# A change to a kernel

A Trainium2 kernel in raw Bass. Each change is traced through the code before it is run; then its result is given, and at the end why.

## The inputs

From the reference program:

~~~python
kernel_name = 'mk_xattn_ffn_d2_seqx_r8_8733a9'
~~~

The reference program's inputs, by name, type and shape:

~~~text
x: float32 [8, 128, 128]
ctx_1024: float32 [8, 128, 128]
L0_xattn_wqg: float32 [128]
L0_xattn_bqg: float32 [128]
L0_xattn_wkg: float32 [128]
L0_xattn_bkg: float32 [128]
L0_xattn_wvg: float32 [128]
L0_xattn_bvg: float32 [128]
L0_xattn_wql: float32 [128]
L0_xattn_bql: float32 [128]
L0_xattn_wkl: float32 [128]
L0_xattn_bkl: float32 [128]
L0_xattn_wvl: float32 [128]
L0_xattn_bvl: float32 [128]
L0_xattn_wp: float32 [128]
L0_xattn_bp: float32 [128]
L0_ffn_sim_matrix: float32 [128, 16]
L0_ffn_gates: float32 [16]
L0_ffn_q_proj: float32 [16, 128, 64]
L0_ffn_k_proj: float32 [16, 128, 64]
L0_ffn_v_proj: float32 [16, 128, 64]
L0_ffn_o_proj: float32 [16, 64, 128]
L1_xattn_Wk: float32 [128, 128]
L1_xattn_bk: float32 [128]
L1_xattn_Wq: float32 [128, 128]
L1_xattn_bq: float32 [128]
L1_xattn_Wc: float32 [128, 128]
L1_xattn_bc: float32 [128]
L1_ffn_Wg: float32 [128, 8]
L1_ffn_W1: float32 [8, 128, 176]
L1_ffn_W2: float32 [8, 128, 176]
L1_ffn_W3: float32 [8, 176, 128]
L1_ffn_Ws1: float32 [128, 352]
L1_ffn_Ws2: float32 [128, 352]
L1_ffn_Ws3: float32 [352, 128]
~~~

## The kernel

This version passes the check below. Parts that the changes do not touch are left out, as marked.

~~~python
from contextlib import ExitStack
import concourse.bass as bass
from concourse import mybir
F32 = mybir.dt.float32
F32R = mybir.dt.float32r
BF16 = mybir.dt.bfloat16
I32 = mybir.dt.int32
ALU = mybir.AluOpType
ACT = mybir.ActivationFunctionType
AX = mybir.AxisListType
NB = 8
T = 128
C = 128
H0, D0 = 4, 32
E0, HD = 16, 64
H1, D1 = 16, 8
E1, HID = 8, 176
HS = 2 * HID
HALF = NB // 2
EPS = 1e-5
NEG = -1e30
RUP = HS + E1 * HID
NSHARED = -(-HS // 128)
NROUTED = E1 * HID // 128
NCH = NSHARED + NROUTED
S0_SCALE = C ** -0.5
A_SCALE = HD ** -0.5
S1_SCALE = D1 ** -0.5
Q3 = 4 * NB + 2
F4 = Q3 + 4 * NB + 4
LAST = F4 + 2 * NCH + 3
WQG, BQG, WQL, BQL, WVG, BVG, WVL, BVL, WP = range(9)
R_BP, R_BC, R_BK, R_BQ = range(4)
def bc(ap, axis, n):
    a = ap.unsqueeze(axis)
    shape = list(a.shape)
    shape[axis] = n
    return a.to_broadcast(shape)
def diag(tile, start):
    a = tile.rearrange("p h c -> p (h c)")
    return bass.AP(a.tensor, a.offset + start, [list(a.ap[0]), [128 + D1, 8], [1, D1]])
def build(nc, x_d, ctx_d, ctxT_d, cols_d, rows_d, kv_d, wattn_d, wqkv_d, wo_d, wa_d, wb_d, wdn_d, wg_d, out_d):
    with ExitStack() as ctx:
        def sb(name, shape, dt=F32):
            return ctx.enter_context(nc.sbuf_tensor(name, shape, dt))
        def sem(name):
            return ctx.enter_context(nc.semaphore(name))
        xr = sb("xr", [T, NB, C])
        cx = sb("cx", [T, NB, C])
        cxT = sb("cxT", [C, NB * T])
# ... lines 51 to 55 left out
        kv = sb("kv", [C, 4, D0])
        wattn = sb("wattn", [C, 3, C])
        wqkv = sb("wqkv", [C, E0, 3 * HD])
        wo = sb("wo", [2 * HD, E0 // 2, C])
# ... lines 60 to 131 left out
        ry = sb("ry", [64, 2, T])
        yT = sb("yT", [C, 2, T])
        vT = exT[:, :, :].rearrange("p a n -> p (a n)").rearrange("p (v n) -> p v n", v=2)
        bd = ex[:, :, :].rearrange("p a n -> p (a n)").rearrange("p (v b n) -> p v b n", v=2, b=NB)
# ... lines 136 to 140 left out
        PB = [ctx.enter_context(nc.psum_tensor(f"bank{i}", [128, 512], F32)) for i in range(8)]
# ... lines 142 to 157 left out
        k1_used = sem("k1_used"); s_used = sem("s_used"); x1_ready = sem("x1_ready"); lg_used = sem("lg_used")
        x2_ready = sem("x2_ready"); kp_used = sem("kp_used"); x3_ready = sem("x3_ready"); xbc_ready = sem("xbc_ready")
        nmx_ready = sem("nmx_ready"); mixw_ready = sem("mixw_ready");
        k1_ready = sem("k1_ready"); sim2_ready = sem("sim2_ready"); simsum_ready = sem("simsum_ready")
        ssq_ready = sem("ssq_ready"); simr_ready = sem("simr_ready"); simn_ready = sem("simn_ready")
        egate_ready = sem("egate_ready"); vT_ready = sem("vT_ready")
        xn1_ready = sem("xn1_ready"); s_ready = sem("s_ready"); sc_ready = sem("sc_ready"); sce_ready = sem("sce_ready")
        bd_ready = sem("bd_ready"); att_ready = sem("att_ready")
        xn2_ready = sem("xn2_ready"); xn2T_ps = sem("xn2T_ps"); xn2T_ready = sem("xn2T_ready")
        lg_ps = sem("lg_ps"); gin_ready = sem("gin_ready"); gex_ready = sem("gex_ready")
        parts_ready = sem("parts_ready"); rwT_ps = sem("rwT_ps"); rwT_ready = sem("rwT_ready")
        rb_ready = sem("rb_ready"); hm_ready = sem("hm_ready"); qkv_done = sem("qkv_done")
        qk_ready = sem("qk_ready"); qkT_ps = sem("qkT_ps"); qkT_ready = sem("qkT_ready")
        s2_ps = sem("s2_ps"); s2_ready = sem("s2_ready"); p2_ready = sem("p2_ready"); pn_ready = sem("pn_ready")
        pT2_ps = sem("pT2_ps"); pT2_ready = sem("pT2_ready"); aT_ps = sem("aT_ps"); aT_ready = sem("aT_ready")
        mix_ready = sem("mix_ready"); o_ready = sem("o_ready")
        kp_ready = sem("kp_ready"); ksp_ready = sem("ksp_ready"); ksT_ps = sem("ksT_ps"); ks_ready = sem("ks_ready")
        xn3_ready = sem("xn3_ready"); xn3T_ps = sem("xn3T_ps"); xn3T_ready = sem("xn3T_ready")
        qp_ready = sem("qp_ready"); qsp_ready = sem("qsp_ready"); qsT_ps = sem("qsT_ps"); qs_ready = sem("qs_ready")
        km_ready = sem("km_ready"); vm_ready = sem("vm_ready")
        s3_ready = sem("s3_ready"); mx3_ready = sem("mx3_ready"); ex_ready = sem("ex_ready")
        exT_ps = sem("exT_ps"); exT_ready = sem("exT_ready"); pv_done = sem("pv_done")
        yT_ready = sem("yT_ready"); c_ready = sem("c_ready")
        xn4_ready = sem("xn4_ready"); xn4T_ps = sem("xn4T_ps"); xn4T_ready = sem("xn4T_ready")
        rt_ps = sem("rt_ps"); rt_used = sem("rt_used"); rin_ready = sem("rin_ready"); rex_ready = sem("rex_ready")
        wparts_ready = sem("wparts_ready"); wT_ps = sem("wT_ps"); wT_ready = sem("wT_ready")
        up_ready = sem("up_ready"); gated_ready = sem("gated_ready"); prod_ready = sem("prod_ready")
        hid_ready = sem("hid_ready"); down_done = sem("down_done");
        out_ready = sem("out_ready"); stored = sem("stored")
        def bs(hf):
            return slice(HALF * hf, HALF * hf + HALF)
        def head_rows(h):
            return slice(D0 * h, D0 * h + D0)
        def chunk_start(ch):
            return 128 * ch if ch < NSHARED else HS + 128 * (ch - NSHARED)
        def chunk_rows(ch):
            return chunk_start(ch + 1) - chunk_start(ch) if ch + 1 != NSHARED else HS - chunk_start(ch)
        def is_routed(k):
            return k % NCH >= NSHARED
        def n_routed(k):
            return NROUTED * (k // NCH) + max(k % NCH + 1 - NSHARED, 0)
        def routed_chunk(r):
            return (r - 1) // NROUTED * NCH + NSHARED + (r - 1) % NROUTED
        def tail(hf):
            return Q3 + 4 * (HALF * hf + HALF - 1) + (13 if hf else 15)
        def score_bank(u):
            return (0, 2, 7)[u % 3]
        def query_bank(b):
            return 7 if b < HALF else 6
        def pv_bank(b):
            return 4 if b % 2 == 0 else 5
        def router_bank(hf):
            return 5 if hf else 6
        def weights_in(hf):
            return tail(hf) + (6 if hf else 4)
        def b_read(eng, k):
            if is_routed(k):
                eng.wait_ge(prod_ready, n_routed(k))
            else:
                eng.wait_ge(hid_ready, k + 1)
        block = ctx.enter_context(nc.Block())
        @block.sync
        def _(sp):
            sp.dma_start(xr[:, bs(0), :], x_d[:, bs(0), :]).then_inc(ld_x[0], 16)
            sp.dma_start(colsim[:, :], cols_d).then_inc(ld_vec, 16)
            sp.dma_start(rowv[:, :], rows_d.partition_broadcast(128)).then_inc(ld_vec, 16)
            sp.dma_start(cx[:, bs(0), :], ctx_d[:, bs(0), :]).then_inc(ld_ctx[0], 16)
            sp.dma_start(xr[:, bs(1), :], x_d[:, bs(1), :]).then_inc(ld_x[1], 16)
            sp.dma_start(cx[:, bs(1), :], ctx_d[:, bs(1), :]).then_inc(ld_ctx[1], 16)
            sp.dma_start(cxT[:, :], ctxT_d).then_inc(ld_ctxT, 16)
            sp.dma_start(wqkv[:, :, :], wqkv_d).then_inc(ld_qkv, 16)
            sp.dma_start(wattn[:, :, :], wattn_d).then_inc(ld_attn, 16)
            sp.dma_start(wo[:, :, :], wo_d).then_inc(ld_o, 16)
            sp.dma_start(wa[:, :], wa_d).then_inc(ld_up, 16)
            sp.dma_start(wb[:, :], wb_d).then_inc(ld_up, 16)
            sp.dma_start(wg[:, :], wg_d).then_inc(ld_up, 16)
            short = NSHARED - 1
            sp.dma_start(wdn[:, 0:short, :], wdn_d[0:short * 128, :].rearrange("(k p) c -> p k c", p=128)).then_inc(ld_dn, 16)
            sp.dma_start(wdn[0:chunk_rows(short), short, :], wdn_d[short * 128:HS, :]).then_inc(ld_dn, 16)
            sp.dma_start(wdn[:, NSHARED:NCH, :], wdn_d[HS:RUP, :].rearrange("(k p) c -> p k c", p=128)).then_inc(ld_dn, 16)
            for hf in range(2):
                sp.wait_ge(out_ready, hf + 1)
                sp.dma_start(out_d[:, bs(hf), :], xr[:, bs(hf), :]).then_inc(stored, 16)
            sp.wait_ge(stored, 32)
        @block.gpsimd
        def _(pool):
            steps = [0]
            def link(ins):
                steps[0] += 1
                ins.then_inc(pool_step, 1)
                pool.wait_ge(pool_step, steps[0])
# ... lines 249 to 253 left out
            def power(dst, src, signal):
                nc.gpsimd.tensor_tensor(dst, src, m16[:, 0:src.shape[1]], ALU.pow).then_inc(signal, 1)
            def rstd_of(n, k, b0, b1):
                pool.wait_ge(ve_ready, n)
                power(rstd[:, k, b0:b1], ve[:, k, b0:b1], rstd_ready)
# ... lines 259 to 265 left out
            for hf in range(2):
                pool.wait_ge(xn1_ready, hf + 1)
                nc.gpsimd.tensor_tensor(xr[:, bs(hf), :], xr[:, bs(hf), :], bc(rows[:, R_BP, :], 1, HALF), ALU.add).then_inc(xbp_ready, 1)
            nc.gpsimd.memset(parts[:, :, :], 0.0).then_inc(zeroed, 1)
            for hf in range(2):
# ... lines 271 to 282 left out
            def fill_vm(b):
                if b >= 2:
                    pool.wait_ge(pv_done, 4 * (b - 1))
                for g in range(2):
                    ins = nc.gpsimd.tensor_copy(diag(vm[:, b % 2, 8 * g:8 * g + 8, :], 0),
                                                cx[:, b, 64 * g:64 * g + 64].rearrange("p (h i) -> p h i", i=D1))
                ins.then_inc(vm_ready, 1)
            def mask_k(b):
                pool.wait_ge(ks_ready, b + 1)
                if b >= 2:
                    pool.wait_ge(s3_ready, 4 * (b - 1))
                for g in range(4):
                    ins = nc.gpsimd.tensor_tensor(km[:, b % 2, g, :, :], bc(ks[:, b, g, :].bitcast(F32), 1, 4),
                                                  bc(hmask[:, :], 2, T), ALU.mult)
                ins.then_inc(km_ready, 1)
            def add_bc(b):
                pool.wait_ge(xn3_ready, b + 1)
                nc.gpsimd.tensor_tensor(xr[:, b, :], xr[:, b, :], rows[:, R_BC, :], ALU.add).then_inc(xbc_ready, 1)
            pool.wait_ge(ld_ctx[0], 16)
            pool.wait_ge(ld_ctx[1], 16)
# ... lines 303 to 318 left out
        def _(act):
# ... lines 320 to 342 left out
            def take_qkv(b):
                act.wait_ge(qkv_done, 4 * b + 4)
                if b >= 2:
                    act.wait_ge(aT_ps, b - 1)
                bank = PB[0 if b % 2 == 0 else 2]
                nc.scalar.activation(qk[:, b % 2, :], bank[:, 0:2 * HD], ACT.Copy)
                nc.scalar.activation(v2[:, b % 2, :, :], bc(bank[:, 2 * HD:3 * HD], 1, 2), ACT.Copy).then_inc(qk_ready, 1)
            def take_qkT(b):
                act.wait_ge(qkT_ps, b + 1)
                if b >= 2:
                    act.wait_ge(s2_ps, b - 1)
                nc.scalar.activation(qkT[:, b % 2, :, :].rearrange("p a t -> p (a t)"), PB[1][0:HD, 0:2 * T], ACT.Copy).then_inc(qkT_ready, 1)
            def exp2(b):
                act.wait_ge(s2_ready, b + 1)
                act.wait_ge(nmx_ready, b + 1)
                if b >= 2:
                    act.wait_ge(pT2_ps, b - 1)
                nc.scalar.activation(pn[:, b % 2, :], s2[:, b % 2, :], ACT.Exp, bias=nmx2[:, b:b + 1], scale=A_SCALE,
                                     accum_out=den2[:, b:b + 1]).then_inc(p2_ready, 1)
            def take_pT(b):
                act.wait_ge(pT2_ps, b + 1)
                if b >= 2:
                    act.wait_ge(aT_ps, b - 1)
                nc.scalar.activation(pT2[:, b % 2, :], PB[3][:, 0:T], ACT.Copy).then_inc(pT2_ready, 1)
            def take_aT(b):
                act.wait_ge(aT_ps, b + 1)
                if b >= 2:
                    act.wait_ge(mix_ready, 2 * (b - 1))
                nc.scalar.activation(aT[:, b % 2, :], PB[3][:, 0:T], ACT.Copy).then_inc(aT_ready, 1)
            def take_ks(b):
                act.wait_ge(ksT_ps, b + 1)
                nc.scalar.activation(ks[:, b, :, :].rearrange("p g t -> p (g t)"), PB[1][:, :], ACT.Copy).then_inc(ks_ready, 1)
            def take_xn3T(b):
                act.wait_ge(xn3T_ps, b + 1)
                if b >= 1:
                    act.wait_ge(qp_ready, b)
                nc.scalar.activation(xn3T[:, :], PB[query_bank(b)][:, 0:T], ACT.Copy).then_inc(xn3T_ready, 1)
            def take_qs(b):
                act.wait_ge(qsT_ps, b + 1)
                nc.scalar.activation(qs[:, b, :, :].rearrange("p g t -> p (g t)"), PB[query_bank(b)][:, :], ACT.Copy).then_inc(qs_ready, 1)
            def exp3(u):
                act.wait_ge(mx3_ready, u + 1)
                if u >= 4:
                    act.wait_ge(exT_ps, u - 3)
                for j in range(4):
                    last = nc.scalar.activation(ex[:, u % 4, T * j:T * j + T], PB[score_bank(u)][:, T * j:T * j + T],
                                                ACT.Exp, bias=mx3[:, u % 8, j:j + 1])
                last.then_inc(ex_ready, 1)
            def take_exT(v):
                act.wait_ge(exT_ps, v + 1)
                if v >= 4:
                    act.wait_ge(pv_done, v - 3)
                nc.scalar.activation(exT[:, v % 4, :], PB[1 if v % 2 == 0 else 3][:, :], ACT.Copy).then_inc(exT_ready, 1)
            def take_xn4T(hf):
                act.wait_ge(xn4T_ps, hf + 1)
                nc.scalar.activation(xn4T[:, 512 * hf:512 * hf + 512], PB[router_bank(hf)][:, :], ACT.Copy).then_inc(xn4T_ready, 1)
            def router_exp(hf):
                act.wait_ge(rin_ready, hf + 1)
                nc.scalar.activation(gex[:, 0:HALF, 0:E1], gin[:, 0:HALF, 0:E1], ACT.Exp).then_inc(rex_ready, 1)
            def take_wT(hf):
                act.wait_ge(wT_ps, hf + 1)
                nc.scalar.activation(wT[:, 512 * hf:512 * hf + 512], PB[router_bank(hf)][:, 0:256].bitcast(BF16), ACT.Copy).then_inc(wT_ready, 1)
            def silu(k):
                act.wait_ge(up_ready, k + 1)
                if k >= 2:
                    b_read(act, k - 2)
                n = chunk_rows(k % NCH)
                nc.scalar.activation(gated[0:n, k % 2, :], PB[0 if k % 2 == 0 else 2][0:n, :], ACT.Silu).then_inc(gated_ready, 1)
            for s in range(LAST):
                for b in range(NB):
# ... lines 413 to 426 left out
                    if s == 4 * b + 19:
                        take_qs(b)
                if 0 <= s - Q3 - 3 < 4 * NB:
                    take_exT(s - Q3 - 3)
                if 0 <= s - Q3 < 4 * NB:
                    exp3(s - Q3)
                for hf in range(2):
                    if s == tail(hf):
                        take_xn4T(hf)
                    if s == tail(hf) + 2:
                        router_exp(hf)
                    if s == weights_in(hf):
# ... lines 439 to 442 left out
        def _(dve):
            steps = [0]
            def link(ins):
                steps[0] += 1
                ins.then_inc(dve_step, 1)
                dve.wait_ge(dve_step, steps[0])
            V = nc.vector
            def stats(k, b0, b1):
                for b in range(b0, b1):
                    ins = V.bn_stats(st[:, k, b, :], xr[:, b, :])
                link(ins)
                for b in range(b0, b1):
                    ins = V.bn_aggr(mv[:, k, b, :], st[:, k, b, :])
                link(ins)
                V.tensor_scalar(ve[:, k, b0:b1], mv[:, k, b0:b1, 1], EPS, None, ALU.add).then_inc(ve_ready, 1)
            def normalise(dst, k, b0, b1, n, signal):
                dve.wait_ge(rstd_ready, n)
                for b in range(b0, b1):
                    ins = V.tensor_scalar(dst[:, b, :], xr[:, b, :], mv[:, k, b, 0:1], rstd[:, k, b:b + 1],
                                          ALU.subtract, ALU.mult)
                ins.then_inc(signal, 1)
            def first_of_max(f, l, vi, ti, e, n, w):
                link(V.tensor_reduce(gv[:, vi, 0:n], l, AX.X, ALU.max))
                link(V.tensor_tensor(ga[:, 0:n, 0:e], l, bc(gv[:, vi, 0:n], 2, e), ALU.is_equal))
                link(V.tensor_tensor(ga[:, 0:n, 0:e], ga[:, 0:n, 0:e], bc(w, 1, n), ALU.mult))
                link(V.tensor_reduce(gv[:, ti, 0:n], ga[:, 0:n, 0:e], AX.X, ALU.max))
                link(V.tensor_tensor(f, ga[:, 0:n, 0:e], bc(gv[:, ti, 0:n], 2, e), ALU.is_equal))
            def two_best(e, n):
                l, a, b = lg[:, 0:n, 0:e], f1[:, 0:n, 0:e], f2[:, 0:n, 0:e]
                w = order[:, E0 - e:E0]
                first_of_max(a, l, 0, 1, e, n, w)
                link(V.scalar_tensor_tensor(out=gin[:, 0:n, 0:e], in0=a, scalar=-1e30, in1=l, op0=ALU.mult, op1=ALU.add))
                first_of_max(b, gin[:, 0:n, 0:e], 2, 3, e, n, w)
                link(V.tensor_tensor(f1[:, 0:n, 0:e], a, b, ALU.add))
            def weigh(e, n, mask, into, b0):
                p = rw[:, 0:n, 0:e]
                link(V.tensor_tensor(p, gex[:, 0:n, 0:e], mask, ALU.mult))
                link(V.tensor_reduce(gv[:, 4, 0:n], p, AX.X, ALU.add))
                link(V.reciprocal(gv[:, 5, 0:n], gv[:, 4, 0:n]))
                link(V.tensor_tensor(p, p, bc(gv[:, 5, 0:n], 2, e), ALU.mult))
                for j in range(3):
                    part = into[:, b0:b0 + n, j * e:j * e + e]
                    ins = V.tensor_copy(part, p)
                    if j < 2:
                        link(ins)
                        link(V.tensor_tensor(p, p, part, ALU.subtract))
                return ins
            link(V.memset(ones[:, :], 1.0))
            c_ones_done = V.memset(wp2[:, :], 0.0)
# ... lines 492 to 496 left out
            dve.wait_ge(c_id, 1)
            V.tensor_reduce(part16[:, :], ident[:, 0:3 * E0].rearrange("p (m e) -> p e m", m=3), AX.X, ALU.add)
            V.tensor_reduce(part8[:, :], ident[:, 0:3 * E1].rearrange("p (m e) -> p e m", m=3), AX.X, ALU.add)
            V.tensor_reduce(hmask[:, :], ident[:, :].rearrange("p (g j i) -> p j g i", g=4, j=4), AX.XY, ALU.add).then_inc(c_part, 1)
            normalise(xna, 0, 0, HALF, 1, xn1_ready)
            normalise(xna, 0, HALF, NB, 2, xn1_ready)
# ... lines 503 to 518 left out
            for v in range(2):
                ins = V.tensor_tensor(kw[:, v, :, :], kw[:, v, :, :], bc(kb[:, v, :], 1, NB), ALU.add)
            link(ins)
            for v, q in enumerate((BQG, BQL)):
# ... lines 523 to 525 left out
            dve.wait_ge(egate_ready, 1)
            link(V.tensor_scalar(sgate[:, :], sgate[:, :], 1.0, None, ALU.add))
            V.reciprocal(sgate[:, :], sgate[:, :])
            def unit_sim():
                dve.wait_ge(simr_ready, 1)
                V.tensor_tensor(simn[:, :], sim, sim2[:, :], ALU.mult).then_inc(simn_ready, 1)
# ... lines 532 to 539 left out
            dve.wait_ge(s_used, 1)
            link(V.tensor_tensor(sc, sc, sc2, ALU.add))
            for v, q in enumerate((WQG, WQL)):
                ins = V.scalar_tensor_tensor(out=sc[:, v, :, :], in0=sc[:, v, :, :], scalar=cols[:, q:q + 1],
                                             in1=kw[:, v, :, :], op0=ALU.mult, op1=ALU.add)
            link(ins)
            w = sc.rearrange("p v b e -> p (v b) e")
# ... lines 547 to 550 left out
            dve.wait_ge(sce_ready, 1)
            link(V.tensor_reduce(cs[:, :], e, AX.X, ALU.add))
            link(V.reciprocal(cs[:, :], cs[:, :]))
            link(V.scalar_tensor_tensor(out=w, in0=e, scalar=wp2[:, 0:1], in1=bc(cs[:, :], 2, D0), op0=ALU.mult, op1=ALU.mult))
# ... lines 555 to 559 left out
            for hf in range(2):
                dve.wait_ge(att_ready, hf + 1)
                dve.wait_ge(xbp_ready, hf + 1)
                x = xr[:, bs(hf), :].rearrange("p b c -> p (b c)")
                V.tensor_tensor(x, x, PB[4 + hf][:, :], ALU.add).then_inc(x1_ready, 1)
                dve.wait_ge(x1_ready, hf + 1)
                stats(1, HALF * hf, HALF * hf + HALF)
# ... lines 567 to 587 left out
            def scale_hidden(i):
                b, q = i // 4, i % 4
                dve.wait_ge(rb_ready, i + 1)
                if i >= 8:
                    dve.wait_ge(qkv_done, i - 7)
                V.tensor_tensor(hm[:, b % 2, 4 * q:4 * q + 4, :], bc(xn2T[:, b, :], 1, 4),
                                PB[4 if i % 2 == 0 else 6][:, :].rearrange("p (e t) -> p e t", e=4), ALU.mult).then_inc(hm_ready, 1)
            def split(src, dst, hi, lo):
                s4 = bc(src[:, :].rearrange("p (g c) -> p g c", g=4), 2, 2)
                link(V.tensor_copy(dst[:, :, hi, :].bitcast(F32R), s4))
                return V.tensor_tensor(dst[:, :, lo, :], s4, dst[:, :, hi, :], ALU.subtract)
            def split_k(b):
                dve.wait_ge(kp_ready, b + 1)
                V.tensor_tensor(kf[:, :], PB[3][:, 0:C], rows[:, R_BK, :], ALU.add).then_inc(kp_used, 1)
                dve.wait_ge(kp_used, b + 1)
                if b >= 1:
                    dve.wait_ge(ksT_ps, b)
                split(kf, ksp, slice(0, 4, 2), slice(1, 4, 2)).then_inc(ksp_ready, 1)
            def split_q(b):
                dve.wait_ge(qp_ready, b + 1)
                if b >= 1:
                    dve.wait_ge(qsT_ps, b)
                link(V.scalar_tensor_tensor(out=qf[:, :], in0=PB[query_bank(b)][:, 0:C], scalar=S1_SCALE, in1=rows[:, R_BQ, :],
                                            op0=ALU.mult, op1=ALU.add))
                split(qf, qsp, slice(0, 2), slice(2, 4)).then_inc(qsp_ready, 1)
            def softmax2_max(b):
                dve.wait_ge(s2_ps, b + 1)
                V.tensor_tensor_reduce(s2[:, b % 2, :], PB[1][:, 0:T], causal[:, :], 1.0, NEG, ALU.add, ALU.max,
                                       mx2[:, b:b + 1]).then_inc(s2_ready, 1)
                dve.wait_ge(s2_ready, b + 1)
                V.tensor_scalar(nmx2[:, b:b + 1], mx2[:, b:b + 1], -A_SCALE, None, ALU.mult).then_inc(nmx_ready, 1)
            def softmax2_norm(b):
                dve.wait_ge(p2_ready, b + 1)
                link(V.reciprocal(rden2[:, b:b + 1], den2[:, b:b + 1]))
                V.tensor_scalar(pn[:, b % 2, :], pn[:, b % 2, :], rden2[:, b:b + 1], None, ALU.mult).then_inc(pn_ready, 1)
            def mix(b, i):
                dve.wait_ge(mixw_ready, 2 * b + i + 1)
                dve.wait_ge(aT_ready, b + 1)
                if b >= 1:
                    dve.wait_ge(o_ready, b)
                V.tensor_tensor(mixT[:, 4 * i:4 * i + 4, :], bc(aT[:, b % 2, :], 1, 4),
                                PB[5][:, :].rearrange("p (r t) -> p r t", r=4), ALU.mult).then_inc(mix_ready, 1)
            def after_mixture(b):
                dve.wait_ge(o_ready, b + 1)
                V.tensor_tensor(xr[:, b, :], xr[:, b, :], PB[5][:, 0:C], ALU.add).then_inc(x2_ready, 1)
                dve.wait_ge(x2_ready, b + 1)
                stats(2, b, b + 1)
            def softmax3(u):
                b, g = u // 4, u % 4
                bank = PB[score_bank(u)][:, :].rearrange("p (j k) -> p j k", j=4)
                dve.wait_ge(s3_ready, u + 1)
                V.tensor_reduce(mx3[:, u % 8, :], bank, AX.X, ALU.max, negate=True).then_inc(mx3_ready, 1)
            def divide(b):
                dve.wait_ge(pv_done, 4 * b + 4)
                bank = PB[pv_bank(b)][:, 0:2 * T]
                link(V.reciprocal(ry[:, :, :].rearrange("p g t -> p (g t)"), bank[64:128, :]))
                if b >= 2:
                    dve.wait_ge(c_ready, b - 1)
                for g in range(2):
                    ins = V.tensor_tensor(yT[64 * g:64 * g + 64, b % 2, :], ry[:, g, :], bank[0:64, T * g:T * g + T], ALU.mult)
                ins.then_inc(yT_ready, 1)
            def after_attention(b):
                dve.wait_ge(c_ready, b + 1)
                dve.wait_ge(xbc_ready, b + 1)
                V.tensor_tensor(xr[:, b, :], xr[:, b, :], PB[6][:, 0:C], ALU.add).then_inc(x3_ready, 1)
                dve.wait_ge(x3_ready, b + 1)
                stats(3, b, b + 1)
            def route(hf):
                dve.wait_ge(rt_ps, hf + 1)
                V.tensor_copy(lg[:, 0:HALF, 0:E1], PB[router_bank(hf)][:, 0:HALF * E1].rearrange("p (b e) -> p b e", e=E1)).then_inc(rt_used, 1)
                dve.wait_ge(rt_used, hf + 1)
                two_best(E1, HALF)
                V.tensor_tensor(gin[:, 0:HALF, 0:E1], lg[:, 0:HALF, 0:E1], bc(gv[:, 0, 0:HALF], 2, E1), ALU.subtract).then_inc(rin_ready, 1)
            def route_weights(hf):
                dve.wait_ge(zeroed, 3)
                dve.wait_ge(rex_ready, hf + 1)
                weigh(E1, HALF, f1[:, 0:HALF, 0:E1], wparts, HALF * hf).then_inc(wparts_ready, 1)
            def hidden(k):
                ch = k % NCH
                n = chunk_rows(ch)
                bank = PB[7 if k % 2 == 0 else 1][0:n, :]
                dve.wait_ge(gated_ready, k + 1)
                if k >= 3:
                    dve.wait_ge(down_done, k - 2)
                if not is_routed(k):
                    V.tensor_tensor(hid[0:n, k % 3, :], gated[0:n, k % 2, :], bank, ALU.mult).then_inc(hid_ready, 1)
                    return
                if k >= 2:
                    dve.wait_ge(hid_ready, k - 1)
                V.tensor_tensor(prod[:, k % 2, :], gated[:, k % 2, :], bank, ALU.mult).then_inc(prod_ready, 1)
                dve.wait_ge(prod_ready, n_routed(k))
                V.tensor_tensor(hid[:, k % 3, :], prod[:, k % 2, :], PB[3 if n_routed(k) % 2 == 1 else 4][:, :], ALU.mult).then_inc(hid_ready, 1)
            def result(hf):
                dve.wait_ge(down_done, NCH * (hf + 1))
                x = xr[:, bs(hf), :].rearrange("p b c -> p (b c)")
                V.tensor_tensor(x, x, PB[5 if hf else 6][:, :], ALU.add).then_inc(out_ready, 1)
            scale_hidden(0)
            scale_hidden(1)
            dve.wait_ge(c_pool, 3)
            for s in range(LAST):
                for b in range(NB):
                    if s == 4 * b + 7:
                        softmax2_max(b)
                    if s == 4 * b + 8:
                        softmax2_norm(b)
                    if s == 4 * b + 11:
                        mix(b, 0)
                    if s == 4 * b + 12:
                        mix(b, 1)
                    if s == 4 * b + 14:
                        after_mixture(b)
                    if s == 4 * b + 15:
                        normalise(xna, 2, b, b + 1, 5 + b, xn3_ready)
                    if s == 4 * b + 18:
                        split_q(b)
                    if s == 4 * b + 4:
                        split_k(b)
                if s + 2 < 4 * NB:
                    scale_hidden(s + 2)
                if 0 <= s - Q3 < 4 * NB:
                    softmax3(s - Q3)
                for b in range(NB):
                    if s == Q3 + 4 * b + 8:
                        divide(b)
                    if s == Q3 + 4 * b + 10:
                        after_attention(b)
                    if s == Q3 + 4 * b + 12:
                        normalise(xnb, 3, b, b + 1, 5 + NB + b, xn4_ready)
                for hf in range(2):
                    if s == tail(hf) + 2:
                        route(hf)
                    if s == tail(hf) + 3:
                        route_weights(hf)
                if 0 <= s - F4 < 2 * NCH:
                    hidden(s - F4)
                if s - F4 in (NCH + 2, 2 * NCH + 2):
                    result(0 if s - F4 == NCH + 2 else 1)
        @block.tensor
        def _(pe):
            mm = nc.tensor.matmul
            tr = nc.tensor.transpose
            pe.wait_ge(c_ones, 1)
            for hf in range(2):
                pe.wait_ge(xn1_ready, hf + 1)
                pe.wait_ge(ld_ctx[hf], 16)
                for b in range(HALF * hf, HALF * hf + HALF):
                    for h in range(H0):
                        r = head_rows(h)
                        mm(PB[0][r, D0 * b:D0 * b + D0], xna[:, b, r], cx[:, b, r], start=True, stop=True)
                        last = mm(PB[0][r, NB * D0 + b:NB * D0 + b + 1], xna[:, b, r], ones[:, 0:1], start=True, stop=True)
                last.then_inc(s_ready, 1)
                if hf == 0:
                    pe.wait_ge(ld_ctx[1], 16)
                    for b in range(NB):
                        for h in range(H0):
                            r = head_rows(h)
                            last = mm(PB[2][r, D0 * b:D0 * b + D0], ones[:, 0:D0], cx[:, b, r], start=True, stop=True)
                    last.then_inc(k1_ready, 1)
            pe.wait_ge(sim2_ready, 1)
            mm(PB[3][:, 0:E0], ones[:, :], sim2[:, :], start=True, stop=True).then_inc(simsum_ready, 1)
            pe.wait_ge(vT_ready, 2)
            pe.wait_ge(bd_ready, 1)
            for hf in range(2):
                for i in range(HALF):
                    b = HALF * hf + i
                    for v in range(2):
                        last = mm(PB[4 + hf][:, C * i:C * i + C], vT[:, v, T * b:T * b + T], bd[:, v, b, :],
                                  start=(v == 0), stop=(v == 1))
                last.then_inc(att_ready, 1)
# ... lines 757 to 762 left out
            for hf in range(2):
                pe.wait_ge(xn2T_ready, hf + 1)
                for b in range(HALF * hf, HALF * hf + HALF):
                    last = mm(PB[1][:, E0 * b:E0 * b + E0], xn2T[:, b, :], simn[:, :], start=True, stop=True)
            last.then_inc(lg_ps, 1)
            pe.wait_ge(c_sel, 1)
# ... lines 769 to 773 left out
            def spread(i):
# ... lines 775 to 782 left out
                for e in range(4):
                    last = mm(PB[4 if i % 2 == 0 else 6][:, T * e:T * e + T], sel[:, 4 * q + e, :], rwT[:, b, :],
                              start=True, stop=True)
                last.then_inc(rb_ready, 1)
            def project(i):
                b, q = i // 4, i % 4
                bank = PB[0 if b % 2 == 0 else 2]
                pe.wait_ge(hm_ready, i + 1)
                if i == 0:
                    pe.wait_ge(ld_qkv, 16)
                    pe.wait_ge(s_used, 1)
                if i == 4:
                    pe.wait_ge(rwT_ready, 1)
                if q == 0 and b >= 2:
                    pe.wait_ge(qk_ready, b - 1)
                for e in range(4 * q, 4 * q + 4):
                    last = mm(bank[:, 0:3 * HD], hm[:, b % 2, e, :], wqkv[:, e, :], start=(e == 0), stop=(e == E0 - 1))
                last.then_inc(qkv_done, 1)
            def turn_qk(b):
                pe.wait_ge(ks_ready, b) if b >= 1 else pe.wait_ge(lg_used, 1)
                pe.wait_ge(qk_ready, b + 1)
                tr(PB[1][0:HD, 0:T], qk[:, b % 2, 0:HD], ident[:, :])
                tr(PB[1][0:HD, T:2 * T], qk[:, b % 2, HD:2 * HD], ident[:, :]).then_inc(qkT_ps, 1)
            def scores2(b):
                pe.wait_ge(qkT_ready, b + 1)
                mm(PB[1][:, 0:T], qkT[:, b % 2, 0, :], qkT[:, b % 2, 1, :], start=True, stop=True).then_inc(s2_ps, 1)
            def turn_p(b):
                pe.wait_ge(kp_used, b + 2) if b + 1 < NB else pe.wait_ge(aT_ready, b)
                pe.wait_ge(pn_ready, b + 1)
                tr(PB[3][:, 0:T], pn[:, b % 2, :], ident[:, :]).then_inc(pT2_ps, 1)
            def attend2(b):
                pe.wait_ge(pT2_ready, b + 1)
                mm(PB[3][:, 0:T], v2[:, b % 2, :, :].rearrange("p j d -> p (j d)"), pT2[:, b % 2, :], start=True, stop=True).then_inc(aT_ps, 1)
            def project_k(b):
                if b == 0:
                    pe.wait_ge(ld_attn, 16)
                    pe.wait_ge(rwT_ready, 2)
                if b == 1:
                    pe.wait_ge(kp_used, 1)
                if b >= 2:
                    pe.wait_ge(aT_ready, b - 1)
                mm(PB[3][:, 0:C], cxT[:, T * b:T * b + T], wattn[:, 0, :], start=True, stop=True).then_inc(kp_ready, 1)
            def turn_k(b):
                pe.wait_ge(s2_ready, b + 1)
                pe.wait_ge(ksp_ready, b + 1)
                for g in range(4):
                    last = tr(PB[1][:, T * g:T * g + T], ksp[:, g, :, :].rearrange("p a c -> p (a c)"), ident[:, :])
                last.then_inc(ksT_ps, 1)
            def spread_pairs(b, i):
                if i == 0:
                    pe.wait_ge(c_sel, 2)
                    pe.wait_ge(x2_ready, b) if b >= 1 else pe.wait_ge(x1_ready, 2)
                if i == 1:
                    pe.wait_ge(mix_ready, 2 * b + 1)
                for r in range(4):
                    last = mm(PB[5][:, T * r:T * r + T], sel2[:, 4 * i + r, :, :].rearrange("p j d -> p (j d)"), rwT[:, b, :],
                              start=True, stop=True)
                last.then_inc(mixw_ready, 1)
            def project_o(b):
                if b == 0:
                    pe.wait_ge(ld_o, 16)
                pe.wait_ge(mix_ready, 2 * b + 2)
                for r in range(E0 // 2):
                    last = mm(PB[5][:, 0:C], mixT[:, r, :], wo[:, r, :], start=(r == 0), stop=(r == E0 // 2 - 1))
                last.then_inc(o_ready, 1)
            def turn_x3(b):
                if b == 0:
                    pe.wait_ge(xn2T_ready, 2)
                elif b == HALF:
                    pe.wait_ge(hm_ready, 4 * NB)
                else:
                    pe.wait_ge(qs_ready, b)
                if b == NB - 1:
                    pe.wait_ge(x3_ready, 1)
                pe.wait_ge(xn3_ready, b + 1)
                tr(PB[query_bank(b)][:, 0:T], xna[:, b, :], ident[:, :]).then_inc(xn3T_ps, 1)
            def project_q(b):
                pe.wait_ge(xn3T_ready, b + 1)
                mm(PB[query_bank(b)][:, 0:C], xn3T[:, :], wattn[:, 1, :], start=True, stop=True).then_inc(qp_ready, 1)
            def turn_q(b):
                pe.wait_ge(qsp_ready, b + 1)
                for g in range(4):
                    last = tr(PB[query_bank(b)][:, T * g:T * g + T], qsp[:, g, :, :].rearrange("p a c -> p (a c)"), ident[:, :])
                last.then_inc(qsT_ps, 1)
            def scores3(u):
                b, g = u // 4, u % 4
                bank = score_bank(u)
                if u >= 3:
                    pe.wait_ge(ex_ready, u - 2)
                elif bank == 7:
                    pe.wait_ge(qs_ready, HALF)
                else:
                    pe.wait_ge(qk_ready, NB - 1 + u)
                pe.wait_ge(km_ready, b + 1)
                pe.wait_ge(qs_ready, b + 1)
                mm(PB[bank][:, :], qs[:, b, g, :], km[:, b % 2, g, :, :].rearrange("p j k -> p (j k)"),
                   start=True, stop=True).then_inc(s3_ready, 1)
            def turn_ex(v):
                if v == 0:
                    pe.wait_ge(ks_ready, NB)
                elif v == 1:
                    pe.wait_ge(aT_ready, NB)
                else:
                    pe.wait_ge(exT_ready, v - 1)
                pe.wait_ge(ex_ready, v + 1)
                for j in range(4):
                    last = tr(PB[1 if v % 2 == 0 else 3][:, T * j:T * j + T], ex[:, v % 4, T * j:T * j + T], ident[:, :])
                last.then_inc(exT_ps, 1)
            def attend3(w):
                b, g = w // 4, w % 4
                pe.wait_ge(exT_ready, w + 1)
                if g == 0:
                    pe.wait_ge(vm_ready, b + 1)
                    if b == 0:
                        pe.wait_ge(hm_ready, 4 * NB)
                    elif b == 1:
                        pe.wait_ge(x2_ready, NB)
                    else:
                        pe.wait_ge(yT_ready, b - 1)
                for j in range(4):
                    h = 4 * g + j
                    last = mm(PB[pv_bank(b)][:, T * (g // 2):T * (g // 2) + T], vm[:, b % 2, h, :], exT[:, w % 4, T * j:T * j + T],
                              start=(h % 8 == 0), stop=(h % 8 == 7))
                last.then_inc(pv_done, 1)
            def project_c(b):
                if b <= 1:
                    pe.wait_ge(qs_ready, NB - 1 + b)
                if b >= 1:
                    pe.wait_ge(x3_ready, b)
                if b == HALF + 1:
                    pe.wait_ge(rt_used, 1)
                if b == HALF + 2:
                    pe.wait_ge(wT_ready, 1)
                pe.wait_ge(yT_ready, b + 1)
                mm(PB[6][:, 0:C], yT[:, b % 2, :], wattn[:, 2, :], start=True, stop=True).then_inc(c_ready, 1)
            def turn_x4(hf):
                pe.wait_ge(yT_ready, NB) if hf else pe.wait_ge(x3_ready, HALF + 1)
                pe.wait_ge(xn4_ready, HALF * hf + HALF)
                for i in range(HALF):
                    last = tr(PB[router_bank(hf)][:, T * i:T * i + T], xnb[:, HALF * hf + i, :], ident[:, :])
                last.then_inc(xn4T_ps, 1)
            def router(hf):
                pe.wait_ge(xn4T_ready, hf + 1)
                if hf == 0:
                    pe.wait_ge(ld_up, 48)
                for i in range(HALF):
                    b = HALF * hf + i
                    last = mm(PB[router_bank(hf)][:, E1 * i:E1 * i + E1], xn4T[:, T * b:T * b + T], wg[:, :], start=True, stop=True)
                last.then_inc(rt_ps, 1)
            def turn_w(hf):
                pe.wait_ge(rt_used, 2) if hf else pe.wait_ge(x3_ready, HALF + 2)
                pe.wait_ge(wparts_ready, hf + 1)
                for i in range(HALF):
                    last = tr(PB[router_bank(hf)][:, 0:256].bitcast(BF16)[:, T * i:T * i + T], wparts[:, HALF * hf + i, :], identb[:, :])
                last.then_inc(wT_ps, 1)
            def up(k):
                hf, ch = k // NCH, k % NCH
                n = chunk_rows(ch)
                c0 = chunk_start(ch)
                x = xn4T[:, 512 * hf:512 * hf + 512]
                if k < 2:
                    pe.wait_ge(ex_ready, 4 * NB)
                    if k == 1:
                        pe.wait_ge(exT_ready, 4 * NB)
                else:
                    pe.wait_ge(gated_ready, k - 1)
                    b_read(pe, k - 2)
                pe.wait_ge(xn4T_ready, hf + 1)
                mm(PB[0 if k % 2 == 0 else 2][0:n, :], wa[:, c0:c0 + n], x, start=True, stop=True)
                last = mm(PB[7 if k % 2 == 0 else 1][0:n, :], wb[:, c0:c0 + n], x, start=True, stop=True)
                if is_routed(k):
                    r = n_routed(k)
                    if r == 2:
                        pe.wait_ge(yT_ready, NB)
                    if r >= 3:
                        pe.wait_ge(hid_ready, routed_chunk(r - 2) + 1)
                    pe.wait_ge(wT_ready, hf + 1)
                    last = mm(PB[3 if r % 2 == 1 else 4][:, :], selw[:, :, :].rearrange("p e j -> p (e j)")[:, c0 - HS:c0 - HS + 128],
                              wT[:, 512 * hf:512 * hf + 512], start=True, stop=True)
                last.then_inc(up_ready, 1)
            def down(k):
                hf, ch = k // NCH, k % NCH
                n = chunk_rows(ch)
                pe.wait_ge(hid_ready, k + 1)
                if ch == 0:
                    pe.wait_ge(wT_ready, 2) if hf else pe.wait_ge(x3_ready, NB)
                    pe.wait_ge(ld_dn, 48)
                for i in range(HALF):
                    last = mm(PB[5 if hf else 6][:, C * i:C * i + C], hid[0:n, k % 3, T * i:T * i + T], wdn[0:n, ch, :],
                              start=(ch == 0 and i == 0), stop=(ch == NCH - 1), skip_group_check=True)
                last.then_inc(down_done, 1)
            spread(0)
            spread(1)
            for s in range(LAST):
                for b in range(NB):
                    if s == 4 * b + 5:
                        turn_qk(b)
                    if s == 4 * b + 6:
                        scores2(b)
                    if s == 4 * b + 8:
                        turn_k(b)
                    if s == 4 * b + 9:
                        turn_p(b)
                    if s == 4 * b + 10:
                        attend2(b)
                    if s == 4 * b + 11:
                        spread_pairs(b, 0)
                    if s == 4 * b + 12:
                        spread_pairs(b, 1)
                    if s == 4 * b + 13:
                        project_o(b)
                    if s == 4 * b + 16:
                        turn_x3(b)
                    if s == 4 * b + 17:
                        project_q(b)
                    if s == 4 * b + 19:
                        turn_q(b)
                    if s == 4 * b + 3:
                        project_k(b)
                if s + 2 < 4 * NB:
                    spread(s + 2)
                if s < 4 * NB:
                    project(s)
                for b in range(NB):
                    if s == Q3 + 4 * b + 9:
                        project_c(b)
                for hf in range(2):
                    if s == tail(hf):
                        turn_x4(hf)
                    if s == tail(hf) + 1:
                        router(hf)
                    if s == weights_in(hf):
                        turn_w(hf)
                if 0 <= s - Q3 + 1 < 4 * NB:
                    scores3(s - Q3 + 1)
                if 0 <= s - Q3 - 3 < 4 * NB:
                    turn_ex(s - Q3 - 3)
                if 0 <= s - Q3 - 4 < 4 * NB:
                    attend3(s - Q3 - 4)
                if 0 <= s - F4 < 2 * NCH:
                    up(s - F4)
                if 0 <= s - F4 - 2 < 2 * NCH:
                    down(s - F4 - 2)
def kernel(**inputs):
    import numpy as np
    import concourse.bacc as bacc
    from concourse.bass_utils import run_bass_kernel_spmd
    a = {k: np.asarray(v) for k, v in inputs.items()}
    xa, fa, xb, fb = "L0_xattn_", "L0_ffn_", "L1_xattn_", "L1_ffn_"
    ctx = a["ctx_1024"]
    kvecs = np.stack([a[xa + n] for n in ("wkg", "bkg", "wkl", "bkl")])
    laid = {
        "x": a["x"].transpose(1, 0, 2),
        "ctx": ctx.transpose(1, 0, 2),
        "ctxT": ctx.reshape(NB * T, C).T,
        "cols": np.stack([a[xa + n] for n in ("wqg", "bqg", "wql", "bql", "wvg", "bvg", "wvl", "bvl", "wp")] + list(a[fa + "sim_matrix"].T), axis=1),
        "rows": np.concatenate([a[xa + "bp"], a[xb + "bc"], a[xb + "bk"], a[xb + "bq"], a[fa + "gates"]]),
        "kv": kvecs.reshape(4, H0, D0).transpose(1, 0, 2).reshape(H0, 4 * D0),
        "wattn": np.stack([a[xb + n].T for n in ("Wk", "Wq", "Wc")], axis=1),
        "wqkv": np.concatenate([a[fa + n] for n in ("q_proj", "k_proj", "v_proj")], axis=2).transpose(1, 0, 2),
        "wo": a[fa + "o_proj"].reshape(E0 // 2, 2 * HD, C).transpose(1, 0, 2),
        "wa": np.concatenate([a[fb + "Ws1"], a[fb + "W1"].transpose(1, 0, 2).reshape(C, E1 * HID)], axis=1),
        "wb": np.concatenate([a[fb + "Ws2"], a[fb + "W2"].transpose(1, 0, 2).reshape(C, E1 * HID)], axis=1),
        "wdn": np.concatenate([a[fb + "Ws3"], a[fb + "W3"].reshape(E1 * HID, C)], axis=0),
# ... lines 1047 to 1050 left out
    for name, v in laid.items():
        v = np.ascontiguousarray(v)
        arrays[f"{name}_dram"] = v
        args.append(nc.dram_tensor(f"{name}_dram", v.shape, mybir.dt.from_np(v.dtype), kind="ExternalInput").ap())
    out = nc.dram_tensor("out_dram", (T, NB, C), F32, kind="ExternalOutput").ap()
    build(nc, *args, out)
    r = run_bass_kernel_spmd(nc, [arrays], core_ids=[0])
    return np.ascontiguousarray(r.results[0]["out_dram"].transpose(1, 0, 2))
~~~

## The check

Each version is built for the chip and then run in the instruction-level simulator with its race detector on. The run must end, and the outputs must be finite and agree with the reference within bounds. A version can fail by a data race, a semaphore race, a deadlock, NaN or inf, wrong values, a read of memory that it has not written, or a refusal by the build. The simulator fills memory that was never written with NaN and refuses most reads of bytes that still belong to an earlier tile. The race detector takes semaphore waits and drains, with what follows from them, as order. Queue order serves between TensorE's matmuls and transposes, except in the row-tile case below; on another engine it does not order a compute instruction's write after an earlier compute instruction's read, whatever the distance. It also counts as data races, when nothing orders them, two engines on one PSUM bank and 32-partition quadrant, reads included; two matmuls from different row tiles of one tiling mode into one bank and quadrant; and two Pool instructions in which different Q7 cores both read or both write the same 16 partitions, the cores being counted from each operand's start partition. A wait on an engine's compute instruction covers its earlier compute instructions. Most reads of SBUF or PSUM bytes last written under another tensor's name are refused, padding included.

## Change 1, to the kernel above

~~~diff
--- before.py
+++ after.py
@@ -199,7 +199,7 @@
         def routed_chunk(r):
             return (r - 1) // NROUTED * NCH + NSHARED + (r - 1) % NROUTED
         def tail(hf):
-            return Q3 + 4 * (HALF * hf + HALF - 1) + (13 if hf else 15)
+            return Q3 + 4 * (HALF * hf + HALF - 1) + 14
         def score_bank(u):
             return (0, 2, 7)[u % 3]
         def query_bank(b):
@@ -649,7 +649,7 @@
             def after_attention(b):
                 dve.wait_ge(c_ready, b + 1)
                 dve.wait_ge(xbc_ready, b + 1)
-                V.tensor_tensor(xr[:, b, :], xr[:, b, :], PB[6][:, 0:C], ALU.add).then_inc(x3_ready, 1)
+                V.tensor_tensor(xr[:, b, :], xr[:, b, :], PB[pv_bank(b)][:, 0:C], ALU.add).then_inc(x3_ready, 1)
                 dve.wait_ge(x3_ready, b + 1)
                 stats(3, b, b + 1)
             def route(hf):
@@ -709,12 +709,12 @@
                 for b in range(NB):
                     if s == Q3 + 4 * b + 8:
                         divide(b)
-                    if s == Q3 + 4 * b + 10:
+                    if s == Q3 + 4 * b + 11:
                         after_attention(b)
-                    if s == Q3 + 4 * b + 12:
+                    if s == Q3 + 4 * b + 13:
                         normalise(xnb, 3, b, b + 1, 5 + NB + b, xn4_ready)
                 for hf in range(2):
-                    if s == tail(hf) + 2:
+                    if s == tail(hf) + 1:
                         route(hf)
                     if s == tail(hf) + 3:
                         route_weights(hf)
@@ -852,8 +852,6 @@
                     pe.wait_ge(hm_ready, 4 * NB)
                 else:
                     pe.wait_ge(qs_ready, b)
-                if b == NB - 1:
-                    pe.wait_ge(x3_ready, 1)
                 pe.wait_ge(xn3_ready, b + 1)
                 tr(PB[query_bank(b)][:, 0:T], xna[:, b, :], ident[:, :]).then_inc(xn3T_ps, 1)
             def project_q(b):
@@ -898,25 +896,17 @@
                     elif b == 1:
                         pe.wait_ge(x2_ready, NB)
                     else:
-                        pe.wait_ge(yT_ready, b - 1)
+                        pe.wait_ge(x3_ready, b - 1)
                 for j in range(4):
                     h = 4 * g + j
                     last = mm(PB[pv_bank(b)][:, T * (g // 2):T * (g // 2) + T], vm[:, b % 2, h, :], exT[:, w % 4, T * j:T * j + T],
                               start=(h % 8 == 0), stop=(h % 8 == 7))
                 last.then_inc(pv_done, 1)
             def project_c(b):
-                if b <= 1:
-                    pe.wait_ge(qs_ready, NB - 1 + b)
-                if b >= 1:
-                    pe.wait_ge(x3_ready, b)
-                if b == HALF + 1:
-                    pe.wait_ge(rt_used, 1)
-                if b == HALF + 2:
-                    pe.wait_ge(wT_ready, 1)
                 pe.wait_ge(yT_ready, b + 1)
-                mm(PB[6][:, 0:C], yT[:, b % 2, :], wattn[:, 2, :], start=True, stop=True).then_inc(c_ready, 1)
+                mm(PB[pv_bank(b)][:, 0:C], yT[:, b % 2, :], wattn[:, 2, :], start=True, stop=True).then_inc(c_ready, 1)
             def turn_x4(hf):
-                pe.wait_ge(yT_ready, NB) if hf else pe.wait_ge(x3_ready, HALF + 1)
+                pe.wait_ge(x3_ready, NB) if hf else pe.wait_ge(qs_ready, NB)
                 pe.wait_ge(xn4_ready, HALF * hf + HALF)
                 for i in range(HALF):
                     last = tr(PB[router_bank(hf)][:, T * i:T * i + T], xnb[:, HALF * hf + i, :], ident[:, :])
@@ -930,7 +920,7 @@
                     last = mm(PB[router_bank(hf)][:, E1 * i:E1 * i + E1], xn4T[:, T * b:T * b + T], wg[:, :], start=True, stop=True)
                 last.then_inc(rt_ps, 1)
             def turn_w(hf):
-                pe.wait_ge(rt_used, 2) if hf else pe.wait_ge(x3_ready, HALF + 2)
+                pe.wait_ge(rt_used, hf + 1)
                 pe.wait_ge(wparts_ready, hf + 1)
                 for i in range(HALF):
                     last = tr(PB[router_bank(hf)][:, 0:256].bitcast(BF16)[:, T * i:T * i + T], wparts[:, HALF * hf + i, :], identb[:, :])
@@ -953,7 +943,7 @@
                 if is_routed(k):
                     r = n_routed(k)
                     if r == 2:
-                        pe.wait_ge(yT_ready, NB)
+                        pe.wait_ge(x3_ready, NB - 1)
                     if r >= 3:
                         pe.wait_ge(hid_ready, routed_chunk(r - 2) + 1)
                     pe.wait_ge(wT_ready, hf + 1)
@@ -965,7 +955,7 @@
                 n = chunk_rows(ch)
                 pe.wait_ge(hid_ready, k + 1)
                 if ch == 0:
-                    pe.wait_ge(wT_ready, 2) if hf else pe.wait_ge(x3_ready, NB)
+                    pe.wait_ge(wT_ready, hf + 1)
                     pe.wait_ge(ld_dn, 48)
                 for i in range(HALF):
                     last = mm(PB[5 if hf else 6][:, C * i:C * i + C], hid[0:n, k % 3, T * i:T * i + T], wdn[0:n, ch, :],
@@ -1004,7 +994,7 @@
                 if s < 4 * NB:
                     project(s)
                 for b in range(NB):
-                    if s == Q3 + 4 * b + 9:
+                    if s == Q3 + 4 * b + 10:
                         project_c(b)
                 for hf in range(2):
                     if s == tail(hf):
~~~

### Trace

Step 1. The hunks in order.
- `tail(hf)`: offset 15/13 becomes 14. With Q3=34, F4=70, NCH=14: tail(0) 61→60, tail(1) 75→76, and weights_in becomes 64 and 82.
- `after_attention` reads `PB[pv_bank(b)]` (bank 4 or 5) instead of bank 6.
- DVE loop: `after_attention` at s=45+4b (was 44+4b), `normalise(xnb…)` at 47+4b (was 46+4b), `route` at tail+1 (was tail+2).
- `turn_x3`: the `x3_ready` 1 wait at b=7 goes.
- `attend3`: for b>=2, `yT_ready` b-1 becomes `x3_ready` b-1.
- `project_c`: loses its waits on `qs_ready`, `x3_ready`, `rt_used` and `wT_ready`; writes `PB[pv_bank(b)][:, 0:C]`.
- `turn_x4`: waits `x3_ready` 8 (hf=1, bank 5) or `qs_ready` 8 (hf=0, bank 6).
- `turn_w`: waits `rt_used` hf+1.
- `up`, r=2: waits `x3_ready` 7.
- `down`, ch 0: waits `wT_ready` hf+1.
- PE loop: `project_c` at s=44+4b (was 43+4b).

Step 2. Does `project_c(b)` overwrite sums that `divide(b)` still reads? `divide` reads `bank[64:128, :]`, links, then reads `bank[0:64, …]` twice, and the last instruction carries `yT_ready`. `pe.wait_ge(yT_ready, b + 1)` stands before the matmul, and a wait on an engine's compute instruction covers its earlier compute instructions. Closed. All of `attend3(4b..4b+3)` ran at PE s=38+4b..41+4b, ahead in the queue. The output is [128,128] fp32 in one bank with `start=True`, legal.

Step 3. `start=True` clears the bank's written-bits. Is a group open in that bank? At s=44+4b the PE is between `attend3(4b+5)` and `attend3(4b+6)`, both of batch b+1, in the other bank. For b=0 that is bank 4 against the groups in bank 5. Within a batch, h=8 starts columns 128:256 only after h=7 finished columns 0:128. No open group is cleared.

Step 4. Who may write the bank next? `attend3` with b>=2, g=0 waits `x3_ready` b-1, which is the increment of `after_attention(b-2)`, the reader of this very bank. b=2: wait 1, from b=0, bank 4. b=5: wait 4, from b=3, bank 5. b=7: wait 6, from b=5, bank 5. The later g of the batch follow in queue order. `divide(b-2)` is earlier on DVE, so it is covered too. First uses: b=0 waits `hm_ready` 32 (the spread bank 4 readers), b=1 waits `x2_ready` 8 (mixture reads of bank 5). `after_attention(b)` reads after `c_ready` b+1. Both directions are ordered.

Step 5. Deadlock in this new loop? `attend3(4b+8)` at PE s=46+4b needs DVE s=45+4b, which needs `project_c(b)` at PE s=44+4b, which needs `divide(b)` at DVE s=42+4b, which needs PE s=41+4b. On DVE s=45+4b, `softmax3(4b+11)` runs first and needs `scores3(4b+11)`, PE s=44+4b. Every edge goes to an equal or earlier PE position before the waiter. First trip: 46←45←44←42←41. Last such trip b=5: 66←65←64←62←61. No cycle. In DVE s=46, `split_q(7)` needs `project_q(7)` at PE s=45, also earlier.

Step 6. The Pool loop is left out. Its fixed order could place the phase-3 rstd before `mask_k` or `fill_vm`. The `ve` value of batch b now needs PE s=44+4b instead of 43+4b. The PE first needs masks at s=33+4m and vm at s=38+4m, so residues 1 and 2 modulo 4; none of these first needs falls at 44+4b itself. A pool order that worked with 43+4b therefore still works in these respects. Phase-2 stats of b=7 (s=42) still precede phase-3 stats of b=0 (s=45), so the `rstd_ready` numbers 12 and 13 keep their order.

Step 7. Same-engine reuse of `ry`: `divide(b)` writes it before its `c_ready` wait, and `divide(b-1)` read it. DVE queue order would not suffice. `after_attention(b-1)` at s=41+4b waits `c_ready` b, whose `project_c(b-1)` waited `yT_ready` b. That comes before `divide(b)` at s=42+4b, so the reuse is ordered. `yT[b%2]` is guarded by `c_ready` b-1.

Step 8. Bank 6 without c results. `turn_x3(7)` at s=44 waits `qs_ready` 7, the ACT read of the previous query; DVE's `split_q(6)` read is before `qsp_ready` 7, which `turn_q(6)` waited for. The dropped `x3_ready` 1 guarded `project_c(0)` in bank 6, which no longer writes there. `turn_x4(0)` at s=60 waits `qs_ready` 8 (`take_qs(7)`, s=47); the DVE read of b=7 precedes `turn_q(7)`. Closed.

Step 9. Half 0 routing. `turn_x4(0)` needs `xn4_ready` 4: DVE s=59. ACT `take_xn4T(0)` s=60, `router(0)` PE s=61, `route(0)` DVE s=61 (after `after_attention(4)`, which needs PE s=60), `router_exp` ACT s=62, `route_weights` DVE s=63, `turn_w(0)` PE s=64. Each need points back. `turn_w(0)` overwrites bank 6 after `rt_used` 1, the copy out of it; the ACT read was covered by `xn4T_ready` 1. `down(0)` at s=72 waits `wT_ready` 1, and bank 6 has no other reader by then.

Step 10. Half 1 routing. `after_attention(7)` is at DVE s=73, `normalise` at s=75, `turn_x4(1)` at PE s=76. `x3_ready` 8 covers the last read of bank 5, by b=7. `router(1)` PE s=77 needs ACT s=76; even if `silu(6)` stands first there (those ACT lines are left out), it needs `up(6)` at PE s=76, which is earlier. `route(1)` DVE s=77 comes before `hidden(7)`; `up(9)` at PE s=79 is the first b_read of it. `router_exp(1)` ACT 78, `route_weights(1)` DVE 79, `turn_w(1)` PE 82 with `rt_used` 2. `up(14)` at s=84 needs `xn4T_ready` 2, and `down(14)` at s=86 needs `wT_ready` 2 for bank 5. No cycle.

Step 11. Reuse of `lg` and `gin` between halves: `route_weights(0)` waited `rex_ready` 1, which follows `rin_ready` 1, so reads of half 0 are done before `route(1)` writes. The last `rw` read carries `wparts_ready`, waited by `turn_w(0)` ahead of `rt_ps` 2.

Step 12. `up`, r=2 is k=4, s=74, bank 4. The last user of bank 4 is b=6, read by `after_attention(6)`, exactly `x3_ready` 7 (DVE s=69). r=1 uses bank 3, covered by `exT_ready` 32 at k=1. The final `xr` writes: `xn4_ready` 4 and 8 are waited in `turn_x4` ahead of `down_done` 14 and 28, so the earlier normalise reads are ordered although `down(0)` lost `x3_ready` 8.

Step 13. No fault stands in the printed lines. The riskiest new access is `project_c` sharing the attention bank, closed by `yT_ready` b+1 before it and `pe.wait_ge(x3_ready, b - 1)` after it. The hidden Pool and ACT orders leave a small doubt. The forecast is that the version passes.

Verdict before the run: it passes the check (chance of passing: 94 in 100).

### Result

The version passed the check.

## Why change 1 passed

A near version deadlocked:

~~~text
DeadlockException: Deadlock detected!
simulate(): machine quiescent with 7 timeline(s) still parked — deadlock:
  Core 0: DVE waits for PE, PE waits for DVE.
  Core 0: DVE is stuck at I-1442 (TensorReduce, kernel.py:641): s3_ready (Sem186) is 11 and must be >= 12. PE I-2894 (Matmult, kernel.py:880) would add 1, but comes 5 instructions after I-2886, where PE is stuck; 20 more instructions would add to it.
  Core 0: PE is stuck at I-2886 (EventSemaphore, just before kernel.py:860): x3_ready (Sem130) is 0 and must be >= 1. DVE I-1445 (TensorTensor, kernel.py:654) would add 1, but comes 2 instructions after I-1442, where DVE is stuck; 7 more instructions would add to it.
[cut]
~~~

From that version to this one (the hunks that bear on the fault; 4 others are left out):

~~~diff
--- before.py
+++ after.py
@@ -207,6 +207,4 @@
         def pv_bank(b):
             return 4 if b % 2 == 0 else 5
-        def c_bank(b):
-            return 6 if b < NB - 1 else 4
         def router_bank(hf):
             return 5 if hf else 6
@@ -652,5 +650,5 @@
                 dve.wait_ge(c_ready, b + 1)
                 dve.wait_ge(xbc_ready, b + 1)
-                V.tensor_tensor(xr[:, b, :], xr[:, b, :], PB[c_bank(b)][:, 0:C], ALU.add).then_inc(x3_ready, 1)
+                V.tensor_tensor(xr[:, b, :], xr[:, b, :], PB[pv_bank(b)][:, 0:C], ALU.add).then_inc(x3_ready, 1)
                 dve.wait_ge(x3_ready, b + 1)
                 stats(3, b, b + 1)
@@ -855,6 +853,4 @@
                 else:
                     pe.wait_ge(qs_ready, b)
-                if b == NB - 1:
-                    pe.wait_ge(x3_ready, 1)
                 pe.wait_ge(xn3_ready, b + 1)
                 tr(PB[query_bank(b)][:, 0:T], xna[:, b, :], ident[:, :]).then_inc(xn3T_ps, 1)
@@ -901,5 +897,5 @@
                         pe.wait_ge(x2_ready, NB)
                     else:
-                        pe.wait_ge(yT_ready, b - 1)
+                        pe.wait_ge(x3_ready, b - 1)
                 for j in range(4):
                     h = 4 * g + j
@@ -908,16 +904,8 @@
                 last.then_inc(pv_done, 1)
             def project_c(b):
-                if b <= 1:
-                    pe.wait_ge(qs_ready, NB - 1 + b)
-                if 1 <= b < NB - 1:
-                    pe.wait_ge(x3_ready, b)
-                if b == HALF + 1:
-                    pe.wait_ge(rt_used, 1)
-                if b == HALF + 2:
-                    pe.wait_ge(wT_ready, 1)
                 pe.wait_ge(yT_ready, b + 1)
-                mm(PB[c_bank(b)][:, 0:C], yT[:, b % 2, :], wattn[:, 2, :], start=True, stop=True).then_inc(c_ready, 1)
+                mm(PB[pv_bank(b)][:, 0:C], yT[:, b % 2, :], wattn[:, 2, :], start=True, stop=True).then_inc(c_ready, 1)
             def turn_x4(hf):
-                pe.wait_ge(yT_ready, NB) if hf else pe.wait_ge(x3_ready, HALF + 1)
+                pe.wait_ge(x3_ready, NB) if hf else pe.wait_ge(qs_ready, NB)
                 pe.wait_ge(xn4_ready, HALF * hf + HALF)
                 for i in range(HALF):
~~~

The easiest break is the move of `project_c(0)` to PE s=44 and `after_attention(0)` to DVE s=45. In that PE pass `turn_x3(7)` (4·7+16=44) comes before both `project_c(0)` and `scores3(11)`. In DVE s=45 `softmax3(11)` comes before `after_attention(0)`.

The near version kept `if b == NB - 1: pe.wait_ge(x3_ready, 1)` in `turn_x3`. PE parked there with `x3_ready` 0. DVE parked in `softmax3(11)` with `s3_ready` 11 of 12, the missing increment being `scores3(11)` behind the parked wait. The increment of `x3_ready` stood behind DVE's wait. Both in-order queues closed the cycle; the message and the code decide this together.

In the first kernel the wait protected the DVE read of the c sums of batch 0 in bank 6 from query 7's transpose. The near version's `c_bank` still used bank 6 for b<7. Here `project_c` and `after_attention` use `PB[pv_bank(b)]`, so the wait is needless and gone. The shared attention bank is guarded by `pe.wait_ge(yT_ready, b + 1)` before the write, and by `pe.wait_ge(x3_ready, b - 1)` in `attend3` before reuse.

The first kernel had the same wait safely: `project_c(0)` was at s=43 and `after_attention(0)` at DVE s=44, behind only `softmax3(10)`, fed by `scores3(10)` at PE s=43.

The trace in hindsight. The forecast was right. Steps 2, 4 and 5 decided it: `yT_ready` before the write, `x3_ready` b-1 before reuse, and the chain 46+4b, 45+4b, 44+4b, 42+4b, 41+4b, which recounts correctly. Step 8 rightly called the dropped wait's purpose gone with bank 6, but did not notice that keeping it would have deadlocked at s=44.



Step 6 rested on the left-out Pool loop and step 10 partly on left-out ACT lines; the pass settles both for the simulator. It settles nothing about the chip.

To carry over. When a producer and its reader are moved one pass later in a software-pipelined loop, recheck every wait on that reader's semaphore, including one in an unrelated function issued earlier in the same pass. When the buffer moves too, check that the wait still guards something.
